# A change to a kernel

A Trainium2 kernel in raw Bass. Each change is traced through the code before it is run; then its result is given, and at the end why.

## The inputs

From the reference program:

~~~python
kernel_name = 'mk_decoder_postln_d1_seqx_r8_51a411'
~~~

The reference program's inputs, by name, type and shape:

~~~text
x: float32 [4, 256, 256]
ctx_512: float32 [4, 256, 64]
L0_attn_Wq: float32 [256, 256]
L0_attn_Wk: float32 [256, 64]
L0_attn_Wv: float32 [256, 64]
L0_attn_Wo: float32 [256, 256]
L0_xattn_W0: float32 [8, 64, 32]
L0_xattn_a_self0: float32 [8, 32]
L0_xattn_a_neigh0: float32 [8, 32]
L0_xattn_b0: float32 [8, 32]
L0_xattn_W1: float32 [8, 256, 32]
L0_xattn_a_self1: float32 [8, 32]
L0_xattn_a_neigh1: float32 [8, 32]
L0_xattn_b1: float32 [8, 32]
L0_ffn_gate_w: float32 [256, 8]
L0_ffn_gate_b: float32 [8]
L0_ffn_w1: float32 [8, 256, 1024]
L0_ffn_b1: float32 [8, 1024]
L0_ffn_w2: float32 [8, 1024, 256]
L0_ffn_b2: float32 [8, 256]
~~~

## The kernel

This version passes the check below. Parts that the changes do not touch are left out, as marked.

~~~python
from contextlib import ExitStack
import concourse.bass as bass
from concourse import mybir
F32 = mybir.dt.float32
BF16 = mybir.dt.bfloat16
F16 = mybir.dt.float16
U32 = mybir.dt.uint32
I32 = mybir.dt.int32
ALU = mybir.AluOpType
ACT = mybir.ActivationFunctionType
AX = mybir.AxisListType
P = 128
B, S, D = 4, 256, 256
N = B * S
# ... lines 15 to 17 left out
GH, GO, FIN = 8, 32, 64
# ... lines 19 to 31 left out
LAYERS = ((0, 0), (1, 0), (0, 1), (1, 1), (2, 0), (3, 0), (2, 1), (3, 1))
# ... lines 33 to 49 left out
def bc(ap, axis, n):
    a = ap.unsqueeze(axis)
    shape = list(a.shape)
    shape[axis] = n
    return a.to_broadcast(shape)
# ... lines 55 to 72 left out
def decoder_layer(nc, t, out):
    with ExitStack() as ctx:
        def sb(name, shape, dt=F32):
            return ctx.enter_context(nc.sbuf_tensor(name, shape, dt))
        def sem(name):
            return ctx.enter_context(nc.semaphore(name))
        ps = ctx.enter_context(nc.psum_tensor("ps", [P, 8, 512], F32))
        SB, EB, PB, OB, MB = (0, 1), (2, 3), (4, 5), 6, 7
        PROJ = (4, 2)
        w1 = sb("w1", [P, E, 2, F])
        w2 = sb("w2", [P, E, 8, D])
# ... lines 84 to 108 left out
        wq = carve([P, 2, 256])
        wk = carve([P, 2, 64])
# ... lines 111 to 116 left out
        qp = carve([P, B, 3, 2, S], BF16)
        kp = carve([32, B, 3, 2, S], BF16)
        carve = carver(w2[:, 2:E].rearrange("p e k f -> p (e k f)"))
        QS = carve([P, 2, 16, S], BF16)
# ... lines 121 to 167 left out
        before = sb("before", [P, P], BF16)
        ones_b = sb("ones_b", [P, P], BF16)
        KS = sb("KS", [P, 2, 2, 4, S], BF16)
# ... lines 171 to 197 left out
        x2T = KS[:, 0, :, :, :].rearrange("p a g n -> p (a g n)").bitcast(F32)[:, 0:2 * S].rearrange("p (a n) -> p a n", a=2)
        W1now = [KS[:, :, :, :, :].rearrange("p b a g n -> p (b a g n)").bitcast(F16), work[:, 6144:8192].bitcast(F16)]
# ... lines 200 to 222 left out
        tiles_e = sb("tiles_e", [P, E])
        base_e = sb("base_e", [P, E])
        end_e = sb("end_e", [P, E])
        tcl = sb("tcl", [P, TILES])
        te = sb("te", [P, TILES])
        tb = sb("tb", [P, TILES])
        trow = sb("trow", [P, TILES])
        last = sb("last", [P, 1])
        tab = sb("tab", [P, 2 * TILES + E], I32)
        padf = sb("padf", [P, E])
        zero = sb("zero", [P, ROW])
        selc = sb("selc", [16, E + 1])
        b1T = sb("b1T", [P, E * 8])
        qd = nc.dram_tensor("q_parts", (B, 2, 3, 8, 16, S), BF16, kind="Internal").ap()
        kd = nc.dram_tensor("k_parts", (B, 2, 3, 8, 4, S), BF16, kind="Internal").ap()
        xd = nc.dram_tensor("x_rows", (E * SLOT_ROWS, ROW), F32, kind="Internal").ap()
        yd = nc.dram_tensor("y_rows", (3 * N + P, D), F32, kind="Internal").ap()
        ld_x0 = sem("ld_x0")
        ld_const, ld_x, ld_w, ld_gat = (sem(n) for n in ("ld_const", "ld_x", "ld_w", "ld_gat"))
# ... lines 242 to 247 stand in the diff
        vw_ready = sem("vw_ready")
# ... lines 249 to 256 stand in the diff
        mt_full, mt_free = sem("mt_full"), sem("mt_free")
        feat_full, feat_in = sem("feat_full"), sem("feat_in")
        z_turned, z_read = sem("z_turned"), sem("z_read")
        t_full, t_free = sem("t_full"), sem("t_free")
        pv_done = sem("pv_done")
        o_full, o_free = sem("o_full"), sem("o_free")
        wo_ready, x1_ready = sem("wo_ready"), sem("x1_ready")
        var_ready, rstd_ready = sem("var_ready"), sem("rstd_ready")
        wa_ready = sem("wa_ready")
        pt_full, pt_copied = sem("pt_full"), sem("pt_copied")
        sn_full, sn_read, nT_full, nT_read = (sem(n) for n in ("sn_full", "sn_read", "nT_full", "nT_read"))
        nparts_ready = sem("nparts_ready")
        nb_full, nb_fifth, slope_done = sem("nb_full"), sem("nb_fifth"), sem("slope_done")
        masked = sem("masked")
        p_ready, recip_ready, p_scaled = (sem(n) for n in ("p_ready", "recip_ready", "p_scaled"))
        agg_done = sem("agg_done")
        zneg, zexp, z_drained = sem("zneg"), sem("zexp"), sem("z_drained")
        h_ready = sem("h_ready")
        x2_ready = sem("x2_ready")
# ... lines 276 to 305 left out
        def route_bank(b):
            return (OB, SB[0])[b % 2]
        def s_bank(b, k):
            return (EB if b == 1 else SB)[k % 2]
# ... lines 310 to 343 left out
        def _(sp):
            xT_rows = t["xT"].rearrange("(k p) n -> p k n", p=P)
            sp.dma_start(xT[:, :, 0:S], xT_rows[:, :, 0:S]).then_inc(ld_x0, 16)
            sp.dma_start(wq[:, :, :], t["wq"].rearrange("(k p) n -> p k n", p=P)).then_inc(ld_x0, 16)
            sp.dma_start(wk[:, :, :], t["wk"].rearrange("(k p) n -> p k n", p=P)).then_inc(ld_x0, 16)
            sp.dma_start(xT[:, :, S:N], xT_rows[:, :, S:N]).then_inc(ld_x, 16)
            sp.dma_start(wv[:, :, :], t["wv"].rearrange("(k p) n -> p k n", p=P)).then_inc(ld_x, 16)
            x_tok = t["x"].rearrange("(b t p) d -> b p t d", b=B, p=P)
            for b in range(2):
                sp.dma_start(x_sb[:, b], x_tok[b]).then_inc(x_in1[b], 16)
            sp.dma_start(wo[:, :, :], t["wo"].rearrange("(k p) n -> p k n", p=P)).then_inc(ld_w, 16)
            sp.dma_start(ctxT[:, :], t["ctxT"]).then_inc(ld_gat, 16)
            sp.dma_start(w0[:, :], t["w0"]).then_inc(ld_gat, 16)
            sp.dma_start(w1g[:, :, :], t["w1g"].rearrange("(k p) n -> p k n", p=P)).then_inc(ld_gat, 16)
            sp.dma_start(bT[:, :, :], t["bT"]).then_inc(ld_gat, 16)
            sp.dma_start(gw[:, :, :], t["gw"].rearrange("(k p) n -> p k n", p=P)).then_inc(rt_in, 16)
            sp.dma_start(gb[:, :], t["gb"].partition_broadcast(P)).then_inc(rt_in, 16)
            sp.dma_start(rowc[:, :], t["rowc"].partition_broadcast(P)).then_inc(rt_in, 16)
            sp.dma_start(selc[:, :], t["selc"]).then_inc(rt_in, 16)
            sp.dma_start(b1T[:, :], t["b1T"]).then_inc(rt_in, 16)
            for i in range(4):
                sp.dma_start(avec[:, i, :], t["avec"][i, :].partition_broadcast(P)).then_inc(ld_gat, 16)
            def parts(c):
                sp.wait_ge(rem_a, 4 * (c + 1))
                sp.wait_ge(part_a, 4 * (c + 1))
# ... lines 369 to 394 stand in the diff
                    for part in range(MAX_ROWS):
                        r = 64 * par + DATA_ROWS + part
                        q0 = 32 * par + 16 * part
                        sp.dma_start(QS[r:r + 1, b % 2, :, :], mT[q0:q0 + 16, b % 2, :]).then_inc(maxrows_in[b], 16)
            w1_rows = t["w1"].rearrange("e (k p) f -> e p k f", p=P)
            w2_rows = t["w2"].rearrange("e (k p) d -> e p k d", p=P)
            parts(0)
            sp.wait_ge(ones_ready, 2)
            sp.wait_ge(queries_clear, 1)
            stacks(0)
            parts(1)
            stacks(1)
            max_rows(0)
            parts(2)
            parts(3)
            def w1_load(e):
                wait(sp, w1_split, e - 1)
                sp.dma_start(w1raw[:, e % 2], w1_rows[e]).then_inc(w1_in[e % 2], 16)
            def x_load(b):
# ... lines 414 to 426 left out
            sp.wait_ge(x1_ready, B)
            for e in range(E - 2):
                sp.dma_start(w2raw(e), w2_rows[e]).then_inc(w2_in[e], 16)
            sp.wait_ge(x2_ready, B)
# ... lines 431 to 434 left out
            sp.wait_ge(scattered, 16 * 4 * B)
# ... lines 436 to 455 left out
            step(2, 0)
            with sp.Fori(1, 9) as i:
                step(2 * i + 1, 1)
                step(2 * i + 2, 0)
            step(19, 1)
            step(20, 0)
            load_w1(22, 0)
            sp.wait_ge(y_stored[0], 8 * (TILES + 1))
            sp.wait_ge(y_stored[1], 8 * (TILES - 1))
            sp.wait_ge(y_full, TILES)
            y_tok = yd[0:2 * N, :].rearrange("(k t p) d -> p k t d", k=2, p=P)
            for part in range(4):
                for k in range(2):
                    sp.dma_start(yg[:, 2 * part:2 * part + 2, k, :], y_tok[:, k, 2 * part:2 * part + 2, :]
                                 ).then_inc(gathered[part], 16)
            out_rows = out.rearrange("(t p) d -> p t d", p=P)
            for part in range(4):
                sp.wait_ge(out_ready, part + 1)
                sp.dma_start(out_rows[:, 2 * part:2 * part + 2, :], outs[:, 2 * part:2 * part + 2, :]).then_inc(stored, 16)
# ... lines 475 to 480 stand in the diff
                nc.gpsimd.memset(KS[64 * par + 32:64 * par + 64, :, par, :, :], 1.0).then_inc(ones_ready, 1)
            pool.wait_ge(ones_ready, 2)
            nc.gpsimd.memset(VW[:, :, :, :], 0.0).then_inc(ones_ready, 1)
            nc.gpsimd.memset(ones_w[:, :, :], 0.0).then_inc(ones_ready, 1)
            pool.wait_ge(ones_ready, 4)
            for c in range(4):
                nc.gpsimd.memset(ones_w[:, c, DK * c:DK * c + DK], 1.0).then_inc(vw_ready, 1)
            nc.gpsimd.memset(mhalf[:, :], -0.5).then_inc(pool_step, 1)
            pool.wait_ge(ld_const, 16 * 7)
            nc.gpsimd.tensor_copy(ident_b[:, :], ident[:, :]).then_inc(consts_ready, 1)
            nc.gpsimd.tensor_copy(maskS[:, :], cmask[:, 0, :]).then_inc(consts_ready, 1)
            nc.gpsimd.tensor_copy(maskT[:, :], cmask[:, 1, :]).then_inc(consts_ready, 1)
            nc.gpsimd.tensor_copy(before[:, :], umat[:, :]).then_inc(consts_ready, 1)
            nc.gpsimd.memset(delta[:, :, :].rearrange("p h n -> p (h n)").bitcast(U32), 0).then_inc(consts_ready, 1)
# ... lines 495 to 501 stand in the diff
            pool.wait_ge(ids_ready, 2)
            nc.gpsimd.tensor_copy(zero[:, D:D + 1], ids[:, T:T + 1]).then_inc(zero_ready, 1)
            nc.gpsimd.tensor_copy(x2e[:, :, D:D + 1], ids[:, 0:T].unsqueeze(2)).then_inc(ids_ready, 1)
            pool.wait_ge(ids_ready, 3)
            steps = [1]
            def inverse_root(k, n, at):
                at = slice(at, at + n)
                pool.wait_ge(var_ready, k + 1)
                nc.gpsimd.tensor_scalar(vare[:, at], mv[:, at, 1], EPS, None, ALU.add).then_inc(pool_step, 1)
                steps[0] += 1
                pool.wait_ge(pool_step, steps[0])
                nc.gpsimd.tensor_tensor(rstd[:, at], vare[:, at], mhalf[:, at], ALU.pow).then_inc(rstd_ready, 1)
            def windows(b):
                if b >= 2:
                    pool.wait_ge(pv_done, HKV * (b - 1))
                for c in range(4):
                    nc.gpsimd.tensor_copy(VW[:, b % 2, c::4, DK * c:DK * c + DK],
                                          V[:, 2 * b:2 * b + 2].rearrange("p t g d -> p (t g) d")[:, c::4, :]
                                          ).then_inc(vw_ready, 1)
# ... lines 521 to 552 left out
            pool.wait_ge(x2_ready, B)
            nc.gpsimd.memset(sel[:, :, :], 0.0).then_inc(sel_clear, 1)
            nc.gpsimd.memset(brow[:, :], 0.0).then_inc(sel_clear, 1)
            for b in range(2, B):
# ... lines 557 to 589 left out
            for part in range(4):
                inverse_root(2 * B + part, 2, 2 * part)
        @block.scalar
        def _(act):
# ... lines 594 to 600 left out
            def split(c):
                for part in range(2):
                    for kind, dst in enumerate((qp[:, c], kp[:, c])):
                        if part == 0:
# ... lines 605 to 607 left out
                        nc.scalar.activation(dst[:, part], rot[0:(P, 32)[kind], kind], ACT.Copy).then_inc(part_a, 1)
# ... lines 609 to 615 left out
            def exps(b, g, units=range(SLOTS)):
                for u in units:
# ... lines 618 to 621 left out
                    nc.scalar.activation(PT[:, g % 2, u, :], ps[:, SB[k % 2], :], ACT.Exp,
                                         scale=SCALE).then_inc(t_free, 1)
            def copy_maxima(b):
                act.wait_ge(mt_full, b + 1)
                nc.scalar.activation(mT[:, b % 2, :], ps[0:64, pb_bank("mt", b), 0:S // 2].bitcast(BF16), ACT.Copy).then_inc(mt_free, 1)
            def fifth(j):
                act.wait_ge(nb_full, j + 1)
                nc.scalar.activation(nfifth[:, j % 2].rearrange("p a j -> p (a j)"), ps[:, EB[j % 2], :], ACT.Copy,
                                     scale=0.2).then_inc(nb_fifth, 1)
            def gexp(n):
                act.wait_ge(masked, n + 1)
                for i in range(2):
                    ins = nc.scalar.activation(es[:, n % RING, i, :], es[:, n % RING, i, :], ACT.Exp, scale=-1.0,
                                               bias=mx[:, n % RING, i:i + 1],
                                               accum_out=psums[:, n % RING, i:i + 1])
                ins.then_inc(p_ready, 1)
            def pt_copy(n):
                act.wait_ge(pt_full, n + 1)
                if n >= 6:
                    act.wait_ge(agg_done, (n // 2 - 3) // 2 + 1)
                nc.scalar.activation(PTg[:, n // 2 % 3, :, :, n % 2, :], ps[:, pb_bank("p", n), :].rearrange(
                    "p (h j i) -> p h j i", h=2, j=2), ACT.Copy).then_inc(pt_copied, 1)
# ... lines 644 to 653 stand in the diff
                act.wait_ge(w2_in[e], 16)
                act.wait_ge(w1_split, E)
                if 2 <= e < E:
                    act.wait_ge(w2_low, e - 1)
                    act.wait_ge(w2_high, e - 1)
                nc.scalar.activation(W2[:, e, :, 0, :], w2raw(e), ACT.Copy, scale=UP).then_inc(w2_high, 1)
            def steps():
                for k in range(STEPS):
                    li, r = divmod(k, 8)
                    slots = at_step(T_STEP, k)
                    if 1 <= k <= UNITS:
                        gexp(k - 1)
                    if r in (1, 3, 5) and k + 1 < UNITS:
                        fifth((k + 1) // 2)
                    for b, g, u in slots[:2]:
                        exps(b, g, [u])
                    if 0 <= k - 3 < UNITS:
                        pt_copy(k - 3)
                    for b, g, u in slots[2:]:
# ... lines 673 to 721 left out
            copy_x2(B - 1)
            route_exp(B - 1)
# ... lines 724 to 731 left out
            def gelu_tile(n, par):
                e = act.value_load(tab[0:1, bass.ds(n, 1)], min_val=0, max_val=E - 1)
                for half in range(2):
                    cols = slice(512 * half, 512 * half + 512)
                    act.wait_ge(h_full, 2 * n + half + 1)
                    wait(act, gl_done, 2 * n + half - 1)
                    for f in range(4 * half, 4 * half + 4):
                        ins = nc.scalar.activation(hid[:, P * f:P * f + P], ps[:, 2 + 2 * par + half, P * (f % 4):P * (f % 4) + P],
                                                   ACT.Gelu_apprx_tanh, bias=b1T[:, bass.ds(e * 8 + f, 1)], scale=1.0 / UP)
                    ins.then_inc(g_done, 1)
                    act.wait_ge(g_done, 2 * n + half + 1)
                    wait(act, y_full, n - 1)
                    nc.scalar.activation(gp[:, par, 0, 4 * half:4 * half + 4, :].rearrange("p k n -> p (k n)"), hid[:, cols],
# ... lines 745 to 752 left out
        def _(dve):
# ... lines 754 to 758 left out
            nc.vector.memset(QS[:, :, :, :].rearrange("p b h n -> p (b h n)").bitcast(U32), 0).then_inc(queries_clear, 1)
            dve.wait_ge(ld_const, 16 * 7)
            def rotate(c):
                kinds = ((P, ropeq, qp[:, c]), (32, ropek, kp[:, c]))
                dve.wait_ge(proj_ready, c + 1)
                for kind, (rows, table, dst) in enumerate(kinds):
                    src = ps[0:rows, PROJ[c % 2] + kind, :].rearrange("p (e n) -> p e n", e=2)
                    c_, s_, r_ = rc[0:rows, kind], rs[0:rows, kind], rot[0:rows, kind]
                    link(nc.vector.tensor_tensor(c_, src, bc(table[0:rows, 0, :], 1, 2), ALU.mult))
                    link(nc.vector.tensor_tensor(s_, src, bc(table[0:rows, 1, :], 1, 2), ALU.mult))
                    nc.vector.tensor_tensor(r_[:, 0], c_[:, 0], s_[:, 1], ALU.subtract)
                    nc.vector.tensor_tensor(r_[:, 1], s_[:, 0], c_[:, 1], ALU.add).then_inc(rot_done, 1)
                for part in range(2):
                    for kind, (rows, table, dst) in enumerate(kinds):
                        r_ = rot[0:rows, kind]
                        dve.wait_ge(part_a, 4 * c + 2 * part + kind + 1)
                        nc.vector.tensor_tensor(r_ if part == 0 else dst[:, 2], r_, dst[:, part], ALU.subtract
                                                ).then_inc(rem_a, 1)
                        if part == 0:
                            dve.wait_ge(rem_a, 4 * c + kind + 1)
            rotate(0)
            rotate(1)
            rotate(2)
            def fold(nth):
                L, k, i = (0, 0, nth) if nth < 2 else (1, nth // 2 - 1, nth % 2)
                rows = FIN if L == 0 else P
                w = w0[:, :] if L == 0 else w1g[:, k, :]
                o = wa0[:, 8 * i:8 * i + 8] if L == 0 else wa1[:, k, 8 * i:8 * i + 8]
                if nth:
                    dve.wait_ge(wa_ready, nth)
                link(nc.vector.tensor_tensor(watmp[0:rows, :], w, avec[0:rows, 2 * L + i, :], ALU.mult))
                nc.vector.tensor_reduce(o, watmp[0:rows, :].rearrange("p (h o) -> p h o", h=GH), AX.X, ALU.add
                                        ).then_inc(wa_ready, 1)
            def low_w1(e):
                dve.wait_ge(w1_high, e + 1)
                nc.vector.scalar_tensor_tensor(out=W1[:, e, :, 1, :], in0=w1raw[:, e % 2], scalar=UP, in1=W1[:, e, :, 0, :],
                                               op0=ALU.mult, op1=ALU.subtract).then_inc(w1_split, 1)
            def low_w2(e):
                dve.wait_ge(w2_high, e + 1)
# ... lines 798 to 804 stand in the diff
                    if u == 0:
                        o, w = mneg[:, 0, par, 4 * gg:4 * gg + 4], 4
                    else:
                        o, w = mneg[:, 1, par, 4 * gg + 2 * u - 2:4 * gg + 2 * u], 2
                    nc.vector.tensor_reduce(o, ps[:, s_bank(b, k), :].rearrange("p (h j) -> p h j", h=w), AX.X,
                                            ALU.max, negate=True).then_inc(s_free, 1)
            def maxima_parts(b):
                dve.wait_ge(s_free, (b + 1) * HKV * SLOTS)
                if b >= 1:
                    dve.wait_ge(mt_full, b)
                link(nc.vector.tensor_copy(mb[:, :, :, 0, :], mneg[:, :, :, :]))
                nc.vector.tensor_tensor(mb[:, :, :, 1, :], mneg[:, :, :, :], mb[:, :, :, 0, :], ALU.subtract
                                        ).then_inc(mparts, 1)
            def normalise(b, half):
                dve.wait_ge(pv_done, HKV * b + 4 * half + 4)
                link(nc.vector.reciprocal(orv[:, :], ps[:, OB, S:2 * S]))
                nc.vector.tensor_tensor(attnT[:, half, :], ps[:, OB, 0:S], orv[:, :], ALU.mult).then_inc(o_free, 1)
            def norm_in(src, at, n=2):
                for i in range(n):
# ... lines 824 to 845 left out
            def graph_out(b):
                dve.wait_ge(z_turned, b + 1)
                rows = x2[:, 2 * b:2 * b + 2, :]
                z = ps[:, pb_bank("z", LAYERS.index((b, 1))), :].rearrange("p (a d) -> p a d", a=2)
                nc.vector.tensor_tensor(rows, z, x1[:, b % 3], ALU.add).then_inc(z_read, 1)
                dve.wait_ge(z_read, b + 1)
                norm_in(rows, 2)
            def graph_norm(b):
                rows = x2[:, 2 * b:2 * b + 2, :]
                norm_out(norm_x2(b), rows, rows, 2).then_inc(x2_ready, 1)
                dve.wait_ge(x2_ready, b + 1)
            def sn_parts(li):
                dve.wait_ge(sn_full, li + 1)
                sn = ps[:, pb_bank("sn", li), 0:32].rearrange("p (t s h) -> p t s h", t=2, s=2)
                wait(dve, masked, 8 * (li - 1))
                wait(dve, nT_full, li)
                nc.vector.tensor_scalar(sself[:, li % 2], sn[:, :, 0, :], -0.8, None, ALU.mult)
                link(nc.vector.tensor_copy(nparts[:, :, 0, :], sn[:, :, 1, :]))
                nc.vector.tensor_tensor(nrest[:, :, :], sn[:, :, 1, :], nparts[:, :, 0, :], ALU.subtract).then_inc(sn_read, 1)
                dve.wait_ge(sn_read, li + 1)
                link(nc.vector.tensor_copy(nparts[:, :, 1, :], nrest[:, :, :]))
                nc.vector.tensor_tensor(nparts[:, :, 2, :], nrest[:, :, :], nparts[:, :, 1, :], ALU.subtract
                                        ).then_inc(nparts_ready, 1)
            def n_turned(li):
# ... lines 870 to 876 stand in the diff
                b = LAYERS[li][0]
                dve.wait_ge(nb_fifth, n // 2 + 1)
                wait(dve, pt_full, n - RING + 1)
                for i in range(2):
                    ins = nc.vector.scalar_tensor_tensor(
                        out=es[:, n % RING, i, :], in0=ps[:, EB[n // 2 % 2], S * i:S * i + S],
                        scalar=sself[:, li % 2, it, 2 * hp + i:2 * hp + i + 1], in1=nfifth[:, n // 2 % 2, i, :],
                        op0=ALU.add, op1=ALU.min)
                ins.then_inc(slope_done, 1)
                dve.wait_ge(slope_done, n + 1)
                for i in range(2):
                    ins = nc.vector.tensor_tensor_reduce(
                        out=es[:, n % RING, i, :], in0=es[:, n % RING, i, :], in1=Mt[:, b % 2, it, :], scale=1.0,
                        scalar=3.0e38, op0=ALU.add, op1=ALU.min, accum_out=mx[:, n % RING, i:i + 1])
                ins.then_inc(masked, 1)
            def elu_out(li, g):
                b, L = LAYERS[li]
                dve.wait_ge(zexp, 2 * li + g + 1)
                if L == 0 and b >= 1:
# ... lines 896 to 900 left out
            def steps():
                for k in range(STEPS):
# ... lines 903 to 924 left out
                    for b, half in at_step(NORM_STEP, k):
                        normalise(b, half)
# ... lines 927 to 941 left out
            def route_logits(b):
                dve.wait_ge(logit_ready, b + 1)
                nc.vector.tensor_tensor(lg[:, :, :], ps[:, route_bank(b), 0:2 * E].rearrange("p (t e) -> p t e", t=2),
                                        bc(gb[:, :], 1, 2), ALU.add).then_inc(logits_read, 1)
                dve.wait_ge(logits_read, b + 1)
                link(nc.vector.tensor_reduce(lmax[:, :], lg[:, :, :], AX.X, ALU.max))
                link(nc.vector.tensor_tensor(lg[:, :, :], lg[:, :, :], bc(lmax[:, :], 2, E), ALU.subtract))
                nc.vector.tensor_copy(lmax[:, :], lmax[:, :]).then_inc(lexp_in, 1)
            def route_choose(b):
# ... lines 951 to 953 left out
                link(nc.vector.tensor_tensor(prob[:, :, :], prob[:, :, :], bc(lsum[:, :], 2, E), ALU.mult))
# ... lines 955 to 961 left out
                link(nc.vector.scalar_tensor_tensor(out=wk2[:, 2 * b:2 * b + 2, :], in0=top[:, :, 0:2], scalar=1.0 / UP,
                                                    in1=bc(wsum[:, :], 2, 2), op0=ALU.mult, op1=ALU.mult))
                for i in range(2):
                    link(nc.vector.tensor_tensor(oh[:, 2 * b + i], bc(iota_e, 1, 2), bc(topf[:, i, :], 2, E), ALU.is_equal))
                nc.vector.tensor_tensor(chosen[:, :, :], oh[:, 2 * b:2 * b + 2, 0, :], oh[:, 2 * b:2 * b + 2, 1, :], ALU.add).then_inc(chosen_ready, 1)
            def route_slots(b):
                dve.wait_ge(rank_ready, b + 1)
                link(nc.vector.tensor_tensor(pos[:, :, :], ps[:, route_bank(b), 0:2 * E].rearrange("p (t e) -> p t e", t=2),
                                             bc(run[:, :], 1, 2), ALU.add))
                nc.vector.tensor_tensor(run[:, :], run[:, :], ps[:, route_bank(b), 2 * E:3 * E], ALU.add).then_inc(ranks_read, 1)
                link(nc.vector.tensor_tensor(pos[:, :, :], pos[:, :, :], bc(stride_e, 1, 2), ALU.add))
                for i in range(2):
                    link(nc.vector.tensor_tensor(ohp[:, i], oh[:, 2 * b + i], bc(pos[:, i, :], 1, 2), ALU.mult))
# ... lines 975 to 978 left out
            def tables():
                link(nc.vector.tensor_tensor(big[:, 0:E, :], bc(run[:, :], 2, E), bc(tile_j, 1, E), ALU.is_gt))
                link(nc.vector.tensor_reduce(tiles_e[:, :], big[:, 0:E, :], AX.X, ALU.add))
                link(nc.vector.tensor_tensor(big[:, 0:E, :], lower, bc(tiles_e[:, :], 1, E), ALU.mult))
# ... lines 983 to 986 left out
                link(nc.vector.tensor_tensor(big[:, :, :], bc(tcl[:, :], 2, E), bc(end_e[:, :], 1, TILES), ALU.is_ge))
                link(nc.vector.tensor_reduce(te[:, :], big[:, :, :], AX.X, ALU.add))
                link(nc.vector.tensor_tensor(big2[:, :, :], big[:, :, :], bc(tiles_e[:, :], 1, TILES), ALU.mult))
# ... lines 990 to 1020 left out
            route_choose(B - 2)
            route_logits(B - 1)
            route_slots(B - 2)
            route_choose(B - 1)
            route_slots(B - 1)
# ... lines 1026 to 1047 left out
            def low_half(n, par, half):
                g = gp[:, par, :, 4 * half:4 * half + 4, :].rearrange("p s k n -> p s (k n)")
                dve.wait_ge(gh_done, 2 * n + half + 1)
                nc.vector.tensor_tensor(g[:, 1, :], hid[:, 512 * half:512 * half + 512], g[:, 0, :], ALU.subtract
# ... lines 1052 to 1079 left out
            def combine(part):
                dve.wait_ge(gathered[part], 16 * 2)
                for k in range(2):
                    for i in range(2 * part, 2 * part + 2):
                        ins = nc.vector.scalar_tensor_tensor(out=x2[:, i, :], in0=yg[:, i, k, :], scalar=wk2[:, i, k:k + 1],
                                                             in1=x2[:, i, :], op0=ALU.mult, op1=ALU.add)
                    link(ins)
                norm_in(x2[:, 2 * part:2 * part + 2, :], 2 * part)
            def final_norm(part):
                tiles = slice(2 * part, 2 * part + 2)
                norm_out(2 * B + part, outs[:, tiles, :], x2[:, tiles, :], 2 * part).then_inc(out_ready, 1)
            for part in range(5):
                if part < 4:
                    combine(part)
                if part >= 1:
                    final_norm(part - 1)
        @block.tensor
        def _(pe):
            def project(c):
                tok = slice(S * c, S * c + S)
                wait(pe, rot_done, 2 * (c - 1))
                for kind, (w, rows) in enumerate(((wq, P), (wk, 32))):
                    for e in range(2):
                        for k in range(2):
                            ins = nc.tensor.matmul(ps[0:rows, PROJ[c % 2] + kind, S * e:S * e + S],
# ... lines 1105 to 1110 stand in the diff
            project(1)
            for tt in range(T):
                for k in range(2):
                    ins = nc.tensor.matmul(ps[:, MB, 64 * tt:64 * tt + 64], xT[:, k, 128 * tt:128 * tt + 128],
                                           wv[:, k, :], start=(k == 0), stop=(k == 1))
# ... lines 1116 to 1127 stand in the diff
                        wait(pe, t_free, b * HKV * SLOTS)
                for u in units:
                    k = (b * HKV + g) * SLOTS + u
                    if k >= 2:
                        pe.wait_ge(s_free, k - 1)
                    bank = ps[:, s_bank(b, k), :]
                    if u == 0:
                        nc.tensor.matmul(bank.rearrange("p (h j) -> p h j", h=4), maskS[:, :], bc(ident_b[:, :], 1, 4),
                                         start=True, stop=False, skip_group_check=True)
                        for i in range(4):
                            ins = nc.tensor.matmul(bank[:, 128 * i:128 * i + 128],
                                                   QS[:, b % 2, 4 * gg + i, 0:128],
                                                   KS[:, b % 2, par, gg, 0:128],
                                                   start=False, stop=True, skip_group_check=True)
                    else:
                        nc.tensor.matmul(bank.rearrange("p (h j) -> p h j", h=2)[:, :, 128:256], maskS[:, :],
                                         bc(ident_b[:, :], 1, 2), start=True, stop=False, skip_group_check=True)
                        for i in range(2):
                            ins = nc.tensor.matmul(bank[:, 256 * i:256 * i + 256],
                                                   QS[:, b % 2, 4 * gg + 2 * u - 2 + i, 128:256],
                                                   KS[:, b % 2, par, gg, 0:256],
                                                   start=False, stop=True, skip_group_check=True)
                    ins.then_inc(s_full, 1)
            def turn_maxima(b):
                pe.wait_ge(mparts, b + 1)
                if b == 0:
                    pe.wait_ge(rot_done, 6)
                pb_wait(pe, "mt", b)
                dst = ps[0:64, pb_bank("mt", b), 0:S // 2].bitcast(BF16)
                for qt in range(2):
                    ins = nc.tensor.transpose(dst[:, 128 * qt:128 * qt + 128],
# ... lines 1159 to 1165 stand in the diff
                for u in units:
                    k = (b * HKV + g) * SLOTS + u
                    if k >= 2:
                        pe.wait_ge(t_free, k - 1)
                    bank = ps[:, SB[k % 2], :]
                    if u < 2:
                        nc.tensor.matmul(bank.rearrange("p (h j) -> p h j", h=2)[:, :, 0:128], maskT[:, :],
                                         bc(ident_b[:, :], 1, 2), start=True, stop=False, skip_group_check=True)
                        ins = nc.tensor.matmul(bank.rearrange("p (h j) -> p h j", h=2),
                                               KS[:, b % 2, par, gg, 0:128],
                                               QS[:, b % 2, 4 * gg + 2 * u:4 * gg + 2 * u + 2, :],
                                               start=False, stop=True, skip_group_check=True)
                    else:
                        nc.tensor.matmul(bank.rearrange("p (h j) -> p h j", h=4), maskT[:, :],
                                         bc(ident_b[:, :], 1, 4), start=True, stop=False, skip_group_check=True)
                        ins = nc.tensor.matmul(bank.rearrange("p (h j) -> p h j", h=4),
                                               KS[:, b % 2, par, gg, 128:256],
                                               QS[:, b % 2, 4 * gg:4 * gg + 4, 128:256],
                                               start=False, stop=True, skip_group_check=True)
                    ins.then_inc(t_full, 1)
            def values(b, g):
# ... lines 1187 to 1193 left out
                for kt in range(2):
                    for part, w in enumerate((VW[:, b % 2, kt * HKV + g, :], ones_w[:, c, :])):
                        for i in range(4):
                            pt = PT[:, g % 2, i // 2, S * (i % 2):S * (i % 2) + S] if kt == 0 else \
                                PT[:, g % 2, 2, P * i:P * i + P]
                            ins = nc.tensor.matmul(ps[32 * i:32 * i + 32, OB, S * part + P * kt:S * part + S], w, pt,
                                                   start=(c == 0 and kt == 0 and part == 0), stop=(c == 3 and kt == 1 and part == 1),
# ... lines 1201 to 1220 left out
            def self_neigh(li):
                kt, src, _, wa = layer_in(*LAYERS[li])
# ... lines 1223 to 1230 left out
            def features(li):
                kt, src, w, _ = layer_in(*LAYERS[li])
# ... lines 1233 to 1285 left out
            def steps():
                for k in range(STEPS):
# ... lines 1288 to 1295 left out
                    for units, (b, g, u) in slots[:2]:
                        units(b, g, [u])
                    for b, g in at_step(V_STEP, k):
                        values(b, g)
                    for units, (b, g, u) in slots[2:]:
                        units(b, g, [u])
# ... lines 1302 to 1316 left out
                    for b, half in at_step(NORM_STEP, k):
                        if half == 1:
# ... lines 1319 to 1328 left out
            def turn_x2(b):
                pe.wait_ge(x2_ready, b + 1)
                pe.wait_ge(x1_ready, B)
                wait(pe, ranks_read, b - 1)
                turn(ps[:, route_bank(b), :], x2[:, 2 * b:2 * b + 2, :]).then_inc(x2_turned, 1)
            def logits(b):
                pe.wait_ge(x2T_ready, b + 1)
                for i in range(2):
                    for k in range(2):
                        ins = nc.tensor.matmul(ps[:, route_bank(b), E * i:E * i + E], x2T[:, k, 128 * i:128 * i + 128], gw[:, k, :],
                                               start=(k == 0), stop=(k == 1))
                ins.then_inc(logit_ready, 1)
            def ranks(b):
                pe.wait_ge(chosen_ready, b + 1)
                pe.wait_ge(logits_read, b + 1)
                nc.tensor.matmul(ps[:, route_bank(b), 0:E], before[:, :], chosen[:, 0, :], start=True, stop=True)
                nc.tensor.matmul(ps[:, route_bank(b), E:2 * E], before[:, :], chosen[:, 1, :], start=True, stop=False)
                nc.tensor.matmul(ps[:, route_bank(b), E:2 * E], ones_b[:, :], chosen[:, 0, :], start=False, stop=True)
                nc.tensor.matmul(ps[:, route_bank(b), 2 * E:3 * E], ones_b[:, :], chosen[:, 0, :], start=True, stop=False)
                nc.tensor.matmul(ps[:, route_bank(b), 2 * E:3 * E], ones_b[:, :], chosen[:, 1, :], start=False, stop=True
                                 ).then_inc(rank_ready, 1)
# ... lines 1350 to 1355 stand in the diff
                if g >= 1:
                    values(0, g - 1)
                if g == 4:
                    pe.wait_ge(rt_in, 80)
                    pe.wait_ge(ld_gat, 16 * 8)
                    pe.wait_ge(wa_ready, 6)
                    self_neigh(0)
                    features(0)
                if g >= 3:
                    scores(1, g - 3)
                if g == 7:
                    turn_n(0)
            for g in range(6, HKV):
                scores(1, g)
            attn_proj(0)
            turn_maxima(1)
            spread_n(0)
            for g in range(2):
                scores_t(1, g)
            steps()
            turn_x2(B - 1)
            logits(B - 1)
            ranks(B - 2)
            ranks(B - 1)
# ... lines 1380 to 1389 left out
            def mm1(n, par):
# ... lines 1391 to 1393 left out
                for half in range(2):
                    wait(pe, g_done, 2 * n + half - 3)
                    for f in range(4):
                        for k in range(2):
                            for xs, ws in ((0, 0), (1, 0), (0, 1)):
                                c0 = 512 * half + P * f
                                ins = nc.tensor.matmul(ps[:, 2 + 2 * par + half, P * f:P * f + P], w[:, k, ws, c0:c0 + P],
# ... lines 1401 to 1420 left out
                mm1(n, par)
                mm2(n - 1, 1 - par, e_before)
            pe.wait_ge(w1_split, E)
            pe.wait_ge(w2_low, E)
            pe.wait_ge(brow_ready, 1)
            turn_x(0, 0)
            turn_x(1, 1)
            mm1(0, 0)
            step(1, 1)
            step(2, 0)
            tiles_of(pe, step)
            step(21, 1)
            mm1(22, 0)
            mm2(21, 1, expert(21))
            mm2(22, 0, expert(22))
def kernel(**inputs):
    import numpy as np
    import concourse.bacc as bacc
    from concourse import mybir as mb_
# ... lines 1440 to 1447 stand in the diff
    rope = np.stack([np.cos(ang), np.sin(ang)], 1).astype(f32)
    r = np.arange(P)
# ... lines 1450 to 1457 stand in the diff
        "w1g": i["xattn_W1"].transpose(1, 0, 2).reshape(D, D),
        "avec": np.stack([i["xattn_" + n].reshape(D) for n in ("a_self0", "a_neigh0", "a_self1", "a_neigh1")]),
        "bT": np.stack([i["xattn_" + n].reshape(2, P) for n in ("b0", "b1")]).transpose(2, 0, 1),
        "ident": np.eye(P, dtype=f32),
        "ids": np.concatenate([np.arange(N).reshape(T, P), 2 * N + np.arange(P)[None]]).T.astype(f32),
        "cmask": np.stack([above, above.T], 1),
        "ropeq": np.tile(np.repeat(rope, 16, 0), (2, 1, 1)),
        "ropek": np.tile(np.repeat(rope, 4, 0), (2, 1, 1)),
        "umat": (r[:, None] < r[None, :]).astype(f32),
        "gw": i["ffn_gate_w"], "gb": i["ffn_gate_b"],
        "rowc": np.concatenate([np.arange(E), np.arange(E) * SLOT_ROWS, np.arange(E) * P,
                                (np.arange(E)[None, :] < np.arange(E)[:, None]).reshape(-1), np.arange(24)]).astype(f32),
        "b1T": i["ffn_b1"].reshape(E, 8, P).transpose(2, 0, 1).reshape(P, E * 8),
        "b2": np.tile(i["ffn_b2"], (2, 1)),
        "selc": np.concatenate([np.tile(np.eye(E), (2, 1)), np.repeat([[0.0], [-1.0]], E, 0)], 1).astype(f32),
        "w1": i["ffn_w1"], "w2": i["ffn_w2"],
        "delta": -np.tile(np.eye(GH, dtype=f32), (3, 1)),
        "zeros": np.zeros((MAX_ROWS, 16 * S // 2), f32),
    }
# ... lines 1477 to 1484 left out
    return got.results[0]["out_0_dram"].reshape(B, S, D)
~~~

## The check

Each version is built for the chip and then run in the instruction-level simulator with its race detector on. The run must end, and the outputs must be finite and agree with the reference within bounds. A version can fail by a data race, a semaphore race, a deadlock, NaN or inf, wrong values, a read of memory that it has not written, or a refusal by the build. The simulator fills memory that was never written with NaN and refuses most reads of bytes that still belong to an earlier tile.

## Change 1, to the kernel above

~~~diff
--- before.py
+++ after.py
@@ -242,6 +242,7 @@
         consts_ready = sem("consts_ready")
         rows_clear, queries_clear = sem("rows_clear"), sem("queries_clear")
         ones_ready = sem("ones_ready")
+        ones_set = sem("ones_set")
         proj_ready = sem("proj_ready")
         v_ready = sem("v_ready")
         v_done = sem("v_done")
@@ -249,8 +250,8 @@
         rot_done = sem("rot_done")
         part_a = sem("part_a")
         rem_a = sem("rem_a")
-        parts_out = [sem(f"parts_out{c}") for c in range(B)]
-        stacks_in = [sem(f"stacks_in{b}") for b in range(B)]
+        parts_out = [[sem(f"parts_out{c}{par}") for par in range(2)] for c in range(B)]
+        stacks_in = [[sem(f"stacks_in{b}{par}") for par in range(2)] for b in range(B)]
         maxrows_in = [sem(f"maxrows_in{b}") for b in range(B)]
         s_full, s_free = sem("s_full"), sem("s_free")
         mparts = sem("mparts")
@@ -369,26 +370,25 @@
                 for par in range(2):
                     sp.dma_start(qd[c, par].rearrange("a (e p) h n -> (p h) (a e) n", e=2),
                                  qp[64 * par:64 * par + 64, c].rearrange("p a e n -> p (a e) n")
-                                 ).then_inc(parts_out[c], 16)
+                                 ).then_inc(parts_out[c][par], 16)
                     sp.dma_start(kd[c, par].rearrange("a (e p) h n -> (p h) (a e) n", e=2),
                                  kp[16 * par:16 * par + 16, c].rearrange("p a e n -> p (a e) n")
-                                 ).then_inc(parts_out[c], 16)
+                                 ).then_inc(parts_out[c][par], 16)
             def stacks(b):
-                sp.wait_ge(parts_out[b], 4 * 16)
                 if b >= 2:
                     sp.wait_ge(t_full, HKV * SLOTS * (b - 1))
-                for part, (j, n) in enumerate(((0, 3), (3, 2), (5, 1))):
-                    for par in range(2):
+                for par in range(2):
+                    sp.wait_ge(parts_out[b][par], 2 * 16)
+                    for part, (j, n) in enumerate(((0, 3), (3, 2), (5, 1))):
                         rows = slice(64 * par + 8 * j, 64 * par + 8 * (j + n))
                         sp.dma_start(QS[rows, b % 2, :, :].rearrange("p h n -> p (h n)"),
-                                     bc(qd[b, par, part].rearrange("p h n -> p (h n)"), 0, n)).then_inc(stacks_in[b], 16)
+                                     bc(qd[b, par, part].rearrange("p h n -> p (h n)"), 0, n)).then_inc(stacks_in[b][par], 16)
                         sp.dma_start(KS[rows, b % 2, par, :, :], kd[b, par, 0:n].rearrange("a p h n -> (a p) h n")
-                                     ).then_inc(stacks_in[b], 16)
-                if b >= 2:
-                    for par in range(2):
+                                     ).then_inc(stacks_in[b][par], 16)
+                    if b >= 2:
                         r = 64 * par + DATA_ROWS
                         sp.dma_start(QS[r:r + MAX_ROWS, b % 2, :, :].rearrange("p h n -> p (h n)").bitcast(F32), t["zeros"]
-                                     ).then_inc(stacks_in[b], 16)
+                                     ).then_inc(stacks_in[b][par], 16)
             def max_rows(b):
                 sp.wait_ge(mt_free, b + 1)
                 for par in range(2):
@@ -475,6 +475,7 @@
             sp.wait_ge(stored, 64)
         @block.gpsimd
         def _(pool):
+            nc.gpsimd.memset(ones_b[:, :], 1.0).then_inc(ones_set, 1)
             nc.gpsimd.memset(KS[:, :, :, :, :].rearrange("p b a g n -> p (b a g n)").bitcast(U32), 0).then_inc(rows_clear, 1)
             pool.wait_ge(rows_clear, 1)
             for par in range(2):
@@ -495,7 +496,6 @@
             nc.gpsimd.memset(nT[:, :, :].rearrange("p l n -> p (l n)").bitcast(U32), 0).then_inc(consts_ready, 1)
             pool.wait_ge(consts_ready, 6)
             nc.gpsimd.tensor_copy(delta[0:24, :, :], bc(delta8[:, :], 2, P)).then_inc(consts_ready, 1)
-            nc.gpsimd.memset(ones_b[:, :], 1.0).then_inc(consts_ready, 1)
             nc.gpsimd.memset(run[:, :], 0.0).then_inc(consts_ready, 1)
             nc.gpsimd.memset(mone[:, :], -1.0).then_inc(ids_ready, 1)
             nc.gpsimd.memset(zero[:, :], 0.0).then_inc(ids_ready, 1)
@@ -644,10 +644,11 @@
             def high_w1(e):
                 if e == 0:
                     for c in range(B):
-                        act.wait_ge(parts_out[c], 4 * 16)
+                        for par in range(2):
+                            act.wait_ge(parts_out[c][par], 2 * 16)
                     act.wait_ge(v_ready, 1)
                     act.wait_ge(wa_ready, 6)
-                    act.wait_ge(consts_ready, 9)
+                    act.wait_ge(consts_ready, 8)
                 act.wait_ge(w1_in[e % 2], 16 * (e // 2 + 1))
                 nc.scalar.activation(W1[:, e, :, 0, :], w1raw[:, e % 2], ACT.Copy, scale=UP).then_inc(w1_high, 1)
             def high_w2(e):
@@ -798,7 +799,7 @@
                 nc.vector.scalar_tensor_tensor(out=W2[:, e, :, 1, :], in0=w2raw(e), scalar=UP, in1=W2[:, e, :, 0, :],
                                                op0=ALU.mult, op1=ALU.subtract).then_inc(w2_low, 1)
             def maxima(b, g, units=range(SLOTS)):
-                par, gg = g % 2, g // 2
+                par, gg = g // 4, g % 4
                 for u in units:
                     k = (b * HKV + g) * SLOTS + u
                     dve.wait_ge(s_full, k + 1)
@@ -870,7 +871,7 @@
                 dve.wait_ge(nT_full, li + 1)
                 wait(dve, nb_full, 4 * (li - 1))
                 if li == 0:
-                    dve.wait_ge(consts_ready, 9)
+                    dve.wait_ge(consts_ready, 8)
                 nc.vector.tensor_copy(nT[0:24, li % 2], ps[0:24, pb_bank("nT", li), 0:S // 2].bitcast(BF16)).then_inc(nT_read, 1)
             def mask_max(n):
                 li, hp, it = unit(n)
@@ -1105,6 +1106,12 @@
                                                    w[:, k, rows * e:rows * e + rows], xT[:, k, tok],
                                                    start=(k == 0), stop=(k == 1))
                 ins.then_inc(proj_ready, 1)
+            def keep_warm(n):
+                for _ in range(n):
+                    nc.tensor.matmul(ps[:, SB[0], :].rearrange("p (h j) -> p h j", h=4), ones_b[:, :], bc(ones_b[:, :], 1, 4),
+                                     start=True, stop=True)
+            pe.wait_ge(ones_set, 1)
+            keep_warm(10)
             pe.wait_ge(ld_x0, 48)
             project(0)
             pe.wait_ge(ld_x, 32)
@@ -1116,12 +1123,13 @@
             ins.then_inc(v_ready, 1)
             project(2)
             project(3)
-            pe.wait_ge(consts_ready, 9)
+            pe.wait_ge(consts_ready, 8)
             pe.wait_ge(v_done, 1)
             def scores(b, g, units=range(SLOTS)):
-                par, gg = g % 2, g // 2
+                par, gg = g // 4, g % 4
+                if gg == 0 and 0 in units:
+                    pe.wait_ge(stacks_in[b][par], 16 * (6 if b < 2 else 7))
                 if g == 0 and 0 in units:
-                    pe.wait_ge(stacks_in[b], 16 * (12 if b < 2 else 14))
                     if b == 1:
                         pe.wait_ge(rot_done, 2 * B)
                     else:
@@ -1159,7 +1167,7 @@
                                               mb[:, qt].rearrange("p a b h -> p (a b h)"), ident_b[:, :])
                 ins.then_inc(mt_full, 1)
             def scores_t(b, g, units=range(SLOTS)):
-                par, gg = g % 2, g // 2
+                par, gg = g // 4, g % 4
                 if g == 0 and 0 in units:
                     pe.wait_ge(maxrows_in[b], 16 * 4)
                     pe.wait_ge(s_free, (b + 1) * HKV * SLOTS)
@@ -1350,6 +1358,7 @@
             for g in range(HKV):
                 scores(0, g)
             turn_maxima(0)
+            keep_warm(8)
             for g in range(HKV + 1):
                 if g < HKV:
                     scores_t(0, g)
@@ -1440,8 +1449,8 @@
     from concourse.bass_utils import run_bass_kernel_spmd as run
     f32 = np.float32
     i = {k.replace("L0_", ""): np.asarray(v) for k, v in inputs.items()}
-    wq = i["attn_Wq"].reshape(D, 4, 2, 4, 4, 2)
-    wk = i["attn_Wk"].reshape(D, 4, 2, 4, 2)
+    wq = i["attn_Wq"].reshape(D, 2, 4, 4, 4, 2)
+    wk = i["attn_Wk"].reshape(D, 2, 4, 4, 2)
     s = np.arange(S, dtype=f32)
     theta = (f32(1.0) / f32(10000.0) ** (f32(2.0) * np.arange(DK // 2, dtype=f32) / f32(DK))).astype(f32)
     ang = (s[None, :] * theta[:, None]).astype(f32)
@@ -1450,8 +1459,8 @@
     above = np.where(r[:, None] > r[None, :], f32(-3.0e38), f32(0.0)).astype(f32)
     arrays = {
         "xT": i["x"].reshape(N, D).T, "x": i["x"].reshape(N, D), "ctxT": i["ctx_512"].reshape(N, FIN).T,
-        "wq": wq.transpose(0, 5, 2, 4, 1, 3).reshape(D, 256),
-        "wk": wk.transpose(0, 4, 2, 3, 1).reshape(D, 64),
+        "wq": wq.transpose(0, 5, 1, 4, 2, 3).reshape(D, 256),
+        "wk": wk.transpose(0, 4, 1, 3, 2).reshape(D, 64),
         "wv": i["attn_Wv"],
         "wo": i["attn_Wo"].reshape(2, 4, 4, DK, D).transpose(0, 2, 1, 3, 4).reshape(D, D),
         "w0": i["xattn_W0"].transpose(1, 0, 2).reshape(FIN, D),
~~~

### Trace

1. Inventory, in diff order.
 - Semaphores: `ones_set` is new; `parts_out` and `stacks_in` become `[b][par]` pairs.
 - SP: `parts` increments `parts_out[c][par]`. `stacks` loops par outermost, waits 2*16 on its own par, and increments `stacks_in[b][par]`; for b >= 2 the zero rows move inside.
 - Pool: the `ones_b` memset moves to the front and signals `ones_set`; its `consts_ready` increment goes away.
 - ACT: `high_w1` waits on eight `parts_out` entries, and `consts_ready` 9 becomes 8.
 - DVE: `maxima` uses `par, gg = g // 4, g % 4`; its `consts_ready` wait becomes 8.
 - PE: `keep_warm` (bank SB[0] = 0) is called with 10 and with 8. `scores` waits `stacks_in[b][par]` at gg == 0, and the head map changes in `scores` and `scores_t`.
 - Host: `wq` and `wk` are reshaped and transposed anew.

2. Does the head remap agree on both sides? The old wq had dims (D, gg, par, i, p, e) with head 2*gg + par, transposed to (D, e, par, p, gg, i). The new one has dims (D, par, gg, i, p, e) with head 4*par + gg; `transpose(0, 5, 1, 4, 2, 3)` gives (D, e, par, p, gg, i). For wk, `(0, 4, 1, 3, 2)` gives (D, e, par, p, gg), as before. So g = 5 is par 1, gg 1 on the host and in `maxima`, `scores` and `scores_t`. `values` indexes VW by g itself, which is still the natural head number. The max rows go by par and by query head 4*gg + i in both `mneg` and QS, so the map is consistent.

3. `consts_ready`: five increments up to delta, then nT makes 6 (`pool.wait_ge(consts_ready, 6)`), the delta copy 7 and run 8. The target 8 needs all of them, in the printed ACT, DVE and PE waits alike. `ones_b` no longer increments it, and its PE readers, `ranks` included, follow `pe.wait_ge(ones_set, 1)` on the same engine.

4. Is `keep_warm` legal and safe? Stationary `ones_b` is 128x128 bf16. The moving operand is 4 x 128 = 512 columns, so the output is 512 fp32, one bank. `ones_b` is written before `ones_set` reaches 1. The first call writes SB[0] = bank 0 before any score; projections use PROJ banks 4, 5 and 2, 3, and values use bank 7. The second call follows `turn_maxima(0)`, whose `pe.wait_ge(mparts, b + 1)` follows DVE's `dve.wait_ge(s_free, (b + 1) * HKV * SLOTS)` = 24, so all reads of bank 0 by `maxima` have ended. The next writer of that bank, `scores_t(0, 0)`, is PE too; the Trainium skill's page on PSUM says matmuls start and complete in program order. Nothing reads the dummy sums.

5. Counts on the new semaphore pairs. `parts(c)` issues one qd and one kd DMA per par: 32, matching `2 * 16` in `stacks` and in `high_w1`. `stacks(0)` issues 3 parts x 2 DMAs = 6 per par, so 96, matching `16 * 6`; for b = 2 the zeros DMA makes 7, so 112, matching `16 * 7`. Each wait needs the full total of its semaphore, so no early partial count satisfies it.

6. Does each `scores` call wait for everything that it reads? For b = 0, g = 0: par = 0, gg = 0, so PE waits `stacks_in[0][0]` >= 96. The wait on `stacks_in[0][1]` comes only at g = 4. The matmul is
 `QS[:, b % 2, 4 * gg + i, 0:128]` against `KS[:, b % 2, par, gg, 0:128]`.
 Both take all 128 partitions. The par 1 stack writes `rows = slice(64 * par + 8 * j, ...)`, that is QS partitions 64-87, 88-103 and 104-111, slot 0, all heads and all 256 columns. Those bytes lie inside the read of g = 0, unit 0, head 0.

7. Could the zero blocks make the par 1 rows irrelevant? For KS, the par 1 DMA goes to `KS[rows, b % 2, par, :, :]` with par = 1, a different column block from KS[..., 0, ...]; no conflict there, and KS[64:128, 0, 0] stays zero from the memset. QS has no par axis: `QS = carve([P, 2, 16, S], BF16)`. The product with zero hides the value of those rows, but the engine still reads the bytes while the DMA may be writing them.

8. Does any other printed wait order the par 1 QS DMAs before PE's g = 0? Before `scores(0, 0)` PE waits `ones_set`, `ld_x0`, `ld_x`, `proj_ready`-side `rot_done`, `consts_ready` and `v_done`. None is incremented by the `stacks` DMAs. Inside `scores`, the branch for b = 0 reaches `wait(pe, t_free, b * HKV * SLOTS)` with target 0. Some lines of the file are left out, but the body of `scores` from its `def` to the matmul is printed whole.

9. Does SP order help? SP runs par 0's six issues, then `sp.wait_ge(parts_out[b][1], 2 * 16)`, then par 1's six. The par 1 DMAs are issued after the par 0 ones, while PE is released by par 0's completion. The Trainium skill's DMA page says DMAs through the same engine are not ordered in completion and that the order available is the completion semaphore. PE's semaphore covers par 0 only. The old code's single wait of 12*16 held both halves; that removed wait is the one that mattered.

10. Middle and last trips. g = 1, 2 and 3 (k = 3 to 11) read QS[:, 0] over all partitions without a wait on par 1 as well; g = 4 then waits. For b = 2 the par 1 stack and its zeros DMA at row 64 + DATA_ROWS are open in the same way. `scores_t(b, ...)` reads QS too, but follows `maxrows_in[b]`, and PE has passed the g = 4 wait by then. The reuse of QS by b >= 2 is covered on the write side by `sp.wait_ge(t_full, HKV * SLOTS * (b - 1))`.

11. Would another symptom come first? QS was zeroed by the DVE memset (`queries_clear`), so stale rows are finite and multiplied by zeros in KS; neither NaN nor wrong scores follow. Every wait can be met, so no deadlock shows.

12. Weighing: the remap, the counts and the warm-up matmuls close. What stays open is the read of QS partitions 64-111 by `scores(0, 0..3)` with nothing ordering it against the par 1 stack DMAs. It exists on every schedule as an unordered pair, and is met in the first batch. The forecast is a data race on QS in SBUF.

Verdict before the run: it fails with a data race (chance of passing: 5 in 100).

### Result

The version failed with a data race.

~~~text
RaceCondition: Single-core race (core 0)
READ(w2) without proper synchronization with prior op WRITE(w2) that updates stacks_in01 to 16, but this READ only waited on stacks_in01 >= 0. The prior op is SDMA packets on HWDGE queue of SP (qSPDynamicHW) engines 0,1,2 (#31 on engine 0).
Prior Instruction I-89 :  SP DMACopy wait:S[parts_out01]>=32 out=[dt.bfloat16@w2_set+2105344:[[32768, 24], [1, 1], [1, 4096]]] in=[dt.bfloat16@q_parts_set+98304:[[0, 3], [4096, 8], [1, 4096]]] queue=qSPDynamicHW mode=Copy oob_is_err=True cce_op=AluOpType.bypass single_packet=False ant_dge_precooked=False  update:S[stacks_in01]+=16
Current Instruction I-4610 :  PE Matmult out=[dt.float32@ps_set:[[4096, 128], [1, 128]]] in=[dt.bfloat16@KS_set:[[4096, 128], [1, 128]], dt.bfloat16@w2_set+8192:[[32768, 128], [1, 128]]] start_tensor_calc=False stop_tensor_calc=True tile_size=(128, 128) tile_position=(0, 0) 
~~~

## Trying a fix

Step 6 found it. I-89 is the par 1 QS load in batch 0: offset 2105344 = 64 * 32768 + 8192, 24 rows from partition 64, taking `stacks_in01` to 16. I-4610 reads QS over 128 partitions, with `stacks_in01` waited only to 0.

~~~diff
--- before.py
+++ after.py
@@ -1128,6 +1128,7 @@
             def scores(b, g, units=range(SLOTS)):
                 par, gg = g // 4, g % 4
-                if gg == 0 and 0 in units:
-                    pe.wait_ge(stacks_in[b][par], 16 * (6 if b < 2 else 7))
+                if g == 0 and 0 in units:
+                    for half in range(2):
+                        pe.wait_ge(stacks_in[b][half], 16 * (6 if b < 2 else 7))
                 if g == 0 and 0 in units:
                     if b == 1:
~~~

Before its first QS read of each batch, PE now waits for both full totals: 96 per half, or 112 with the zero rows. SP reaches both without needing that batch's scores, so no cycle appears. The head remap, the split stores and stacks and the warm-up matmuls stay; only the early release of the first four heads goes, because their matmuls span both halves. The remaining risk is a second fault in a left-out line that the first one hid. Chance of passing: 91 in 100.

The patched version passed the check.

The run confirms that the race is gone and shows no second fault; it was not run on a chip. The patch cures the fault for the check: at g = 0 PE waits for both halves of the stacks in each batch. It gives up the overlap of heads 0-3 with the par 1 loads. `scores` is the one place to mend: `scores_t` comes after these waits. Batches 1 to 3 were not tested alone.

## Why change 1 failed

The rule that decides the case is from the Trainium skill's page on DMA: data has landed only once the completion semaphore has its full increment. A wait on the par 0 half's semaphore says nothing of the par 1 half's loads, which are issued after it, and QS has no par axis to keep the halves apart. Before the change, one wait for `16 * (12 if b < 2 else 14)` covered both.

By the code a chip's values would likely survive: KS rows 64-127 of block par 0 stay zero from the memset, and QS was zeroed before the stacks, so finite values meet zeros (not run).

On a chip. Only the checker objects to this; by the code and the pages no harm to the result on a chip follows (not run).

The trace in hindsight. Step 6 decided it, by setting the 128-partition read beside the par 1 rows; step 9 named the lost 12*16 wait. One sentence of step 6 says too much: the par 1 stack writes all heads and 256 columns, and of those bytes only head 0, columns 0-127, lie inside the read of unit 0, head 0; the overlap is enough for the race. Step 7's claim that KS hides the rows follows from the printed memsets. The result settles that the pair is a race to the checker. The failing run stopped in batch 0, so it did not show the batch 2 pairs of step 10; the patched version waits for both halves there too.

To carry over. When one wait is split into waits per half, compare the partition range of each operand with the half that its wait covers; zeros in the other operand do not take the extra rows out of the read.
